# Rescheduling the attention loop: a second PSUM bank for the projection and transpose matmuls, a single value-transpose bank, and later steps for splitting, storing and filling queries and keys

A Trainium2 kernel in raw Bass, reviewed for correctness before it was run.

## The reference

~~~python
import numpy as np
import jax
import jax.numpy as jnp
def _softmax(x, axis=-1):
    return jax.nn.softmax(x, axis=axis)
def _gelu(x):
    return jax.nn.gelu(x, approximate=True)
def _silu(x):
    return jax.nn.silu(x)
def _sigmoid(x):
    return jax.nn.sigmoid(x)
def _layernorm(x, axis=-1, eps=1e-05):
    m = jnp.mean(x, axis=axis, keepdims=True)
    v = jnp.var(x, axis=axis, keepdims=True)
    return (x - m) / jnp.sqrt(v + eps)
def _scatter_add(tgt, idx, src, axis=0):
    return tgt.at[idx].add(src)
def _segment_sum(src, seg, n):
    return jax.ops.segment_sum(src, seg, n)
kernel_name = 'mk_conv_preact_d2_conv_nhwc512_r4_dd1042'
def setup_inputs(seed: int=0):
    np.random.seed(seed)
    _w = jnp.asarray
    def _rec_inputs():
        import jax
        import jax.numpy as jnp
        _gk = jax.random.key(seed)
        x = -0.0002091 + 1 * jax.random.normal(jax.random.fold_in(_gk, 1), (16, 28, 28, 128), jnp.float32)
        return x
    x = _rec_inputs()
    def _L0_conv_setup():
        import jax, jax.numpy as jnp
        import numpy as np
        from jax import lax
        NUM_GROUPS = 32
        key = jax.random.key(seed)
        kx, kw = jax.random.split(key)
        B, H, Wd, Cin = (16, 28, 28, 128)
        filters = 128
        x = jax.random.normal(kx, (B, H, Wd, Cin), dtype=jnp.float32)
        W = jax.random.normal(kw, (3, 3, Cin // NUM_GROUPS, filters), dtype=jnp.float32) * 0.05
        return {'x': x, 'W': W}
    _L0_conv_all = _L0_conv_setup()
    _L0_conv_in = {k: v for k, v in _L0_conv_all.items() if k in ('W',)}
    del _L0_conv_all
    def _L1_conv_setup():
        import jax, jax.numpy as jnp
        import numpy as np
        DIM = 128
        HEADS = 16
        HEAD_DIM = DIM // HEADS
        K = 7
        R = (K - 1) // 2
        SCALE = HEAD_DIM ** (-0.5)
        key = jax.random.key(seed)
        k0, k1, k2, k3 = jax.random.split(key, 4)
        x = jax.random.normal(k0, (8, 56, 56, DIM), jnp.float32)
        w_qkv = jax.random.normal(k1, (DIM, 3 * DIM), jnp.float32) * 0.02
        b_qkv = jnp.zeros((3 * DIM,), jnp.float32)
        rpb = jax.random.normal(k2, (HEADS, 2 * K - 1, 2 * K - 1), jnp.float32) * 0.02
        w_proj = jax.random.normal(k3, (DIM, DIM), jnp.float32) * 0.02
        b_proj = jnp.zeros((DIM,), jnp.float32)
        return {'x': x, 'w_qkv': w_qkv, 'b_qkv': b_qkv, 'rpb': rpb, 'w_proj': w_proj, 'b_proj': b_proj}
    _L1_conv_all = _L1_conv_setup()
    _L1_conv_in = {k: v for k, v in _L1_conv_all.items() if k in ('w_qkv', 'b_qkv', 'rpb', 'w_proj', 'b_proj')}
    del _L1_conv_all
    return {'x': x, 'L0_conv_W': _L0_conv_in['W'], 'L1_conv_w_qkv': _L1_conv_in['w_qkv'], 'L1_conv_b_qkv': _L1_conv_in['b_qkv'], 'L1_conv_rpb': _L1_conv_in['rpb'], 'L1_conv_w_proj': _L1_conv_in['w_proj'], 'L1_conv_b_proj': _L1_conv_in['b_proj']}
def reference(x, L0_conv_W, L1_conv_w_qkv, L1_conv_b_qkv, L1_conv_rpb, L1_conv_w_proj, L1_conv_b_proj):
    import jax
    import jax.numpy as jnp
    def _L0_conv_ref(x, W):
        import jax, jax.numpy as jnp
        import numpy as np
        from jax import lax
        NUM_GROUPS = 32
        return lax.conv_general_dilated(x, W, window_strides=(1, 1), padding='SAME', dimension_numbers=('NHWC', 'HWIO', 'NHWC'), feature_group_count=NUM_GROUPS)
    def _L1_conv_ref(x, w_qkv, b_qkv, rpb, w_proj, b_proj):
        import jax, jax.numpy as jnp
        import numpy as np
        DIM = 128
        HEADS = 16
        HEAD_DIM = DIM // HEADS
        K = 7
        R = (K - 1) // 2
        SCALE = HEAD_DIM ** (-0.5)
        B, H, W, C = x.shape
        qkv = (x @ w_qkv + b_qkv).reshape(B, H, W, 3, HEADS, HEAD_DIM)
        qkv = jnp.transpose(qkv, (3, 0, 4, 1, 2, 5))
        q, k, v = (qkv[0] * SCALE, qkv[1], qkv[2])
        start_h = jnp.clip(jnp.arange(H) - R, 0, H - K)
        start_w = jnp.clip(jnp.arange(W) - R, 0, W - K)
        qi_h = jnp.arange(H)
        qi_w = jnp.arange(W)
        logits = []
        for a in range(K):
            ih = start_h + a
            bh = ih + (K - 1) - qi_h
            for b in range(K):
                iw = start_w + b
                bw = iw + (K - 1) - qi_w
                ks = k[:, :, ih][:, :, :, iw]
                bias = rpb[:, bh][:, :, bw]
                logits.append(jnp.einsum('bnhwd,bnhwd->bnhw', q, ks) + bias[None])
        logits = jnp.stack(logits, axis=-1)
        attn = jax.nn.softmax(logits, axis=-1)
        out = jnp.zeros_like(q)
        i = 0
        for a in range(K):
            ih = start_h + a
            for b in range(K):
                iw = start_w + b
                vs = v[:, :, ih][:, :, :, iw]
                out = out + attn[..., i, None] * vs
                i += 1
        out = jnp.transpose(out, (0, 2, 3, 1, 4)).reshape(B, H, W, C)
        return out @ w_proj + b_proj
    def _gn(v, G=32, eps=1e-05):
        B_, H_, W_, C_ = v.shape
        g = v.reshape(B_, H_, W_, G, C_ // G)
        m = jnp.mean(g, axis=(1, 2, 4), keepdims=True)
        s = jnp.var(g, axis=(1, 2, 4), keepdims=True)
        return ((g - m) / jnp.sqrt(s + eps)).reshape(v.shape)
    def _ln_c(v, eps=1e-06):
        m = jnp.mean(v, axis=-1, keepdims=True)
        s = jnp.var(v, axis=-1, keepdims=True)
        return (v - m) / jnp.sqrt(s + eps)
    def _ln_t(v, eps=1e-05):
        m = jnp.mean(v, axis=-1, keepdims=True)
        s = jnp.var(v, axis=-1, keepdims=True)
        return (v - m) / jnp.sqrt(s + eps)
    def _to_tokens(v):
        B_, H_, W_, C_ = v.shape
        return v.reshape(B_, H_ * W_, C_)
    def _from_tokens(t, like):
        return t.reshape(like.shape)
    x = x + _L0_conv_ref(_gn(x), L0_conv_W)
    x = x + _L1_conv_ref(_gn(x), L1_conv_w_qkv, L1_conv_b_qkv, L1_conv_rpb, L1_conv_w_proj, L1_conv_b_proj)
    return x
_drawn_inputs = setup_inputs
def setup_inputs(seed=0):
    import zlib
    import numpy as np
    out = dict(_drawn_inputs(seed))
    spreads = {'L1_conv_b_qkv': (0.0, 0.416), 'L1_conv_b_proj': (0.0, 0.1)}
    factors = {'L1_conv_w_qkv': 8.0, 'L1_conv_rpb': 8.0, 'L1_conv_w_proj': 2.697}
    for name, (base, spread) in spreads.items():
        noise = np.random.default_rng([zlib.crc32(name.encode()), seed]).standard_normal(out[name].shape)
        drawn = base * np.exp(spread * noise) if base else spread * noise
        out[name] = jnp.asarray(drawn.astype(out[name].dtype))
    for name, factor in factors.items():
        out[name] = (out[name] * factor).astype(out[name].dtype)
    return out
~~~

## The kernel before

This version passed the check below.

Parts that the change does not touch are left out, as marked.

~~~python
from contextlib import ExitStack
import concourse.bass as bass
from concourse import mybir
IMAGES, SIDE, CH = 16, 28, 128
POS = SIDE * SIDE
HEADS, HEAD_DIM = 16, 8
WIN, REACH = 7, 3
TABLE = 2 * WIN - 1
HALF = POS // 2
HALF_ROWS = SIDE // 2
NORM_GROUP = 4
PAD = SIDE + 2
PIECES, PIECE = 7, POS // 7
PATCH = 8
ROWS_OF_PATCHES = SIDE // 2
OUTER_PATCHES = 3 * ROWS_OF_PATCHES
MIDDLE_PATCHES = ROWS_OF_PATCHES // 2
PATCHES = OUTER_PATCHES + MIDDLE_PATCHES
CHUNK_Q = PATCH * PATCHES
TILES = 16
OUTER_W, MIDDLE_W, MIDDLE_COL = 16, 10, 9
OUTER_COL = (0, SIDE - OUTER_W)
STRIP = PAD * OUTER_W
MIDDLE_AT = 2 * STRIP
VALUES = MIDDLE_AT + 320
MIDDLE_FIRST, MIDDLE_ROWS = (0, 12), 19
CHUNK_KEYS = STRIP + 192
PAIRS = ((0, 0), (0, 1), (1, 0), (1, 1), (0, 2), (2, 0))
HEAD_ROWS = len(PAIRS) * HEAD_DIM
PEAK_ROW = 2 * HEAD_ROWS
HEAD_PAIRS = HEADS // 2
WINDOWS = 14
OUTER_KINDS = (0, 1, 2, 12, 13)
NEG = -1.0e30
CHUNK_BANKS = 9
PATCH_KEYS = 80
BIAS_PATCHES = 25
# ... lines 38 to 54 left out
BIAS_COLS = 2 * HEADS * PATCH * (3 * len(OUTER_KINDS) + MIDDLE_PATCHES)
# ... lines 56 to 72 left out
PATCH_COL = ((0, 1, 5), (1, 5, 6))
LEFT, WHOLE, RIGHT = (0, 0, 0), (0, 1, 1), (1, 2, 6)
PATCH_SOURCES = [(r, source) for r in range(len(OUTER_KINDS)) for source in (LEFT, WHOLE, RIGHT)]
# ... lines 76 to 80 left out
SEL_OUTER = TABLE * OUTER_W
SEL_MIDDLE_FIRST = -4
SEL_MIDDLE = 24 * MIDDLE_W
SEL_COLS = 24 * SEL_OUTER + 4 * SEL_MIDDLE
TABLE_SPLIT = 7
TABLE_PARTS = (TABLE_SPLIT * TABLE, (TABLE - TABLE_SPLIT) * TABLE)
# ... lines 87 to 99 left out
C_ID, C_GROUP, C_HEAD, C_OUT, CONSTS = 0, 128, 256, 272, 276
# ... lines 101 to 136 left out
def build(nc, x, conv_w, w_qkv, b_qkv, rpb, w_proj, b_proj, const, window, select, out):
    F32, BF16 = mybir.dt.float32, mybir.dt.bfloat16
    ALU, ACT, AX = mybir.AluOpType, mybir.ActivationFunctionType, mybir.AxisListType
    SCALE = float(HEAD_DIM) ** -0.5
    x_mid = nc.dram_tensor("x_mid", (IMAGES, CH, POS), F32, kind="Internal").ap()
    q_parts = nc.dram_tensor("q_parts", (2, 2, len(PAIRS), HEAD_DIM, HEAD_PAIRS, 2 * CHUNK_Q), BF16, kind="Internal").ap()
    k_parts = nc.dram_tensor("k_parts", (2, 2, len(PAIRS), HEAD_DIM, HEAD_PAIRS, 2 * CHUNK_KEYS), BF16, kind="Internal").ap()
    sums = nc.dram_tensor("sums", (2, 8, 2 * CHUNK_Q), F32, kind="Internal").ap()
    ctx = ExitStack()
    with ctx:
        def sb(name, shape, dt=F32):
            return ctx.enter_context(nc.sbuf_tensor(name, shape, dt))
# ... lines 149 to 159 left out
        S = sb("S", [128, 4, 512])
        VT = sb("VT", [128, 4, 4, 64])
# ... lines 162 to 177 left out
        X = area[0][:, :].rearrange("p (i n) -> p i n", n=POS)
# ... lines 179 to 188 left out
        KP, QP = HEAD_PAIRS * CHUNK_KEYS // 2, HEAD_PAIRS * CHUNK_Q
# ... lines 190 to 195 left out
        k23 = [part(1, 5824 + i * CHUNK_KEYS, CHUNK_KEYS, BF16) for i in range(2)]
        rest = part(1, 7168, 2 * CHUNK_KEYS)
        V = [part(1, 8512 + i * VALUES, VALUES) for i in range(2)]
        qf = part(1, 11072, POS)
        qparts = [part(1, 11856 + i * CHUNK_Q, CHUNK_Q, BF16) for i in range(3)]
        KINDS = [(a, n, at, count) for a in range(2) for n, at, count in bias_kinds(a)]
        def turned_bias(k):
            return PS[:, k % 8, 0:64].bitcast(BF16)
        PS = ctx.enter_context(nc.psum_tensor("PS", [128, 8, 512], F32))
        SCORE, SUM, VALUE, PEAK, MISC = 0, 2, 4, 6, 7
        ROWS_IN = 16 * 4
        CREDIT = {"xin_kept": 2, "conv_added": 4, "weighted": 4, "selected": 2, "half": 2,
                  "value_out": 1, "summed": 1, "normed": 1, "out_done": 1}
        EACH = {"misc_in": 20, "misc_out": 20, "rows_in": 4 * ROWS_IN, "scores": 64, "biased": 64, "probs": 64,
                "weighted": 64, "selected": 64, "half": 64, "summed": 64, "qbd": 4, "peak_in": 4 * CHUNK_BANKS,
                "peak_out": 4 * CHUNK_BANKS, "value_in": 4 * WINDOWS, "value_out": 4 * WINDOWS,
                "lead": 6, "rest": 12, "second": 6, "third": 12, "k_stored": 192, "q_stored": 192,
                "sums_out": 128, "packed_in": 64, "recip": 4, "recip_out": 64, "den_in": 128, "normed": 4,
                "xa_in": 32, "xr_in": 32, "residual": 2, "out_done": 32, "xn_ready": 2}
        s = {name: ctx.enter_context(nc.semaphore("s_" + name)) for name in (
# ... lines 216 to 218 left out
        def wait(eng, name, k, j=None, each=None):
            k += CREDIT.get(name, 0)
            assert k >= 0 if j is None else k > 0, (name, k)
            eng.wait_ge(s[name], k if j is None else j * (each or EACH[name]) + k)
        ident, group = cst[:, C_ID:C_ID + 128], cst[:, C_GROUP:C_GROUP + 128]
        MEAN, RSTD = 0, 1
        INITS = 18
        SMALL_LOADS, POOL_LOADS = 16 * 5, 16 * (4 + 32 + 2 + 1)
        MISC_IMAGE, MISC_FIRST = 10, 6
        block = ctx.enter_context(nc.Block())
        MISC_QKV, MISC_PROJECT, MISC_TURN = 0, 12, 14
        SPREAD = {0: range(0, 6), 1: range(6, 11), 2: range(11, 16)}
        FIRST_BANK, RECIPROCAL, NORMALIZE, NEXT_IMAGE = 3, 4, 11, 14
        K_PIECE, Q_PIECE = CHUNK_KEYS // 2, CHUNK_Q
        LEAD = {2: ("k", 0), 3: ("k", 1), 4: ("q", 0)}
        SECOND = {6: ("k", 0), 8: ("k", 1), 10: ("q", 0)}
        REST = {3: ("k", 0), 4: ("k", 1), 5: ("k", 2), 6: ("k", 3), 7: ("q", 0), 8: ("q", 1)}
        THIRD = {9: ("k", 0), 10: ("k", 1), 11: ("k", 2), 12: ("k", 3), 14: ("q", 0), 15: ("q", 1)}
        Q, KEY, VAL = range(3)
        def misc_project(c):
            return MISC_FIRST + MISC_IMAGE * (c // 2) + (9 if c % 2 else 6 if c < 2 * IMAGES else 0)
        def misc_qkv(i, which, half):
            return (MISC_IMAGE * (i - 1) + MISC_FIRST if i else 0) + 2 * (KEY, Q, VAL).index(which) + half
        def misc_turn(i, part):
            return MISC_FIRST + MISC_IMAGE * i + (7 if i < IMAGES else 1) + part
        def new_window(n):
            w = tile_of(0, n)[4]
            return w if n == 0 or tile_of(0, n - 1)[4] != w else None
        def window_for_next(c, n):
            c, n = (c, n + 1) if n + 1 < TILES else (c + 1, 0)
# ... lines 249 to 254 left out
        def _(sp):
            for b in range(2):
                sp.dma_start(xin[b], x[b].rearrange("(k p) c -> p k c", p=PIECE)).then_inc(s[f"xin_in{b}"], 16)
            sp.dma_start(cst[:, :], const).then_inc(s["const_in"], 16)
            sp.dma_start(wqkv[:, :], w_qkv).then_inc(s["loaded"], 16)
# ... lines 260 to 264 left out
            with nc.sync.Fori(0, IMAGES // 2 - 1) as j:
                for b in range(2):
                    wait(sp, "xin_turned", b + 1, j, 2)
                    sp.dma_start(xin[b], x[2 * j + 2 + b].rearrange("(k p) c -> p k c", p=PIECE)).then_inc(s[f"xin_in{b}"], 16)
            with nc.sync.Fori(0, IMAGES // 2) as j:
                for b in range(2):
# ... lines 271 to 282 left out
            def store_queries(j, i):
                wait(sp, "third", 6 * i + 6, j)
                store_parts(q_parts[i % 2], qparts, [q for q, _ in PAIRS], "q_stored")
            def fill_queries(j, c):
                if c % 2 == 0:
                    wait(sp, "q_stored", 96 * (c // 2 + 1), j)
                for l in range(2):
                    sp.dma_start(query_rows[c % 2][HEAD_ROWS * l:HEAD_ROWS * (l + 1), :, l, :, :].rearrange("r g q t -> r g (q t)"),
                                 q_parts[c // 2 % 2, l].rearrange("s d g (a n) -> a (s d) g n", a=2)[c % 2]
                                 ).then_inc(s["rows_in"], 16)
            def fill_keys(j, c):
                if c % 2 == 0:
                    wait(sp, "k_stored", 96 * (c // 2 + 1), j)
                sp.dma_start(key_rows[c % 2][0:PEAK_ROW],
                             k_parts[c // 2 % 2].rearrange("l s d g (a n) -> a (l s d) g n", a=2)[c % 2]
                             ).then_inc(s["rows_in"], 16)
            def move_maxima(j, c):
                wait(sp, "peak_out", (c + 1) * CHUNK_BANKS, j)
                row = query_rows[c % 2][PEAK_ROW:PEAK_ROW + 1].rearrange("o g h q t -> o (g h q) t")
                sp.dma_start(row, mcol[:, :]).then_inc(s["rows_in"], 16)
            def collect_denominators(j, c):
                to = sums[(c + 1) % 2]
                wait(sp, "summed", TILES * c, j)
                for g in range(2):
                    sp.dma_start(to[4 * g:4 * g + 4, :],
# ... lines 308 to 310 left out
                sp.dma_start(packed[:, :], to.rearrange("h n -> (h n)").rearrange("(p n) -> p n", p=128)
                             ).then_inc(s["packed_in"], 16)
            def spread_reciprocals(j, c):
                to = sums[(c + 1) % 2]
                wait(sp, "recip", c + 1, j)
# ... lines 316 to 321 left out
            def store(j, i, img):
                wait(sp, "misc_out", misc_turn(i, 1) + 1, j)
                sp.dma_start(out[img].rearrange("(k p) c -> p k c", p=PIECE), ot[:, :, :]).then_inc(s["out_done"], 16)
            sp.wait_ge(s["x_mid_out"], 16 * IMAGES)
            sp.wait_ge(s["init"], INITS)
# ... lines 327 to 331 left out
            load_next(1)
            fill_queries(None, 0)
            fill_keys(None, 0)
            move_maxima(None, 0)
            sp.wait_ge(s["scores"], 1)
            with nc.sync.Fori(0, IMAGES // 2) as j:
                for c in range(4):
                    i = c // 2
                    collect_denominators(j, c)
                    fill_queries(j, c + 1)
                    spread_reciprocals(j, c)
                    fill_keys(j, c + 1)
                    if c % 2 == 0:
                        load_next((2 * j + i + 2) % IMAGES)
                        store_keys(j, i + 1)
                        move_maxima(j, c + 1)
                        store_queries(j, i + 1)
                        store(j, i, (2 * j + i + IMAGES - 1) % IMAGES)
                    else:
                        load_residual(2 * j + i)
                        move_maxima(j, c + 1)
            collect_denominators(None, 2 * IMAGES)
            spread_reciprocals(None, 2 * IMAGES)
            store(None, IMAGES, IMAGES - 1)
            wait(sp, "out_done", 16 * (IMAGES + 1))
        @block.gpsimd
        def _(pool):
            nc.gpsimd.memset(wproj[:, :, :], 0.0).then_inc(s["cleared"], 1)
            for ap, value in ((padded[0], 0.0), (padded[1], 0.0), (den[:, :], 1.0)):
                nc.gpsimd.memset(ap, value).then_inc(s["cleared"], 1)
# ... lines 362 to 384 left out
            pool.wait_ge(s["mean_in"], 2)
            nc.gpsimd.memset(yo[:, :], 0.0).then_inc(s["init"], 1)
            pool.wait_ge(s["init"], INITS)
            def add_heads(j, c, n):
                t0, count = tile_of(c % 2, n)[:2]
                T = TILES * c + n
                q = PATCH * count
                wait(pool, "selected", T + 1, j)
                if n == 0:
                    wait(pool, "normed", c, j)
                m = masked[:, n % 2, 0:8 * q].rearrange("p (g h q) -> p g h q", g=2, h=4)
                h = halves[:, n % 2, 0:4 * q].rearrange("p (g h q) -> p g h q", g=2, h=2)
# ... lines 397 to 401 left out
            def add_residual(j, i, img):
                wait(pool, "misc_out", misc_project(2 * i) + 1, j)
                wait(pool, "xr_in", 16 * (i + 1), j)
                nc.gpsimd.tensor_tensor(yo[:, :], yo[:, :], xr[:, :], ALU.add).then_inc(s["residual"], 1)
            def subtract_lead(j, i, kind, piece):
                a, h = divmod(piece, 2)
                if kind == "k":
# ... lines 409 to 411 left out
                else:
                    wait(pool, "lead", 3 * i + 3, j)
                    v, at = qf, slice(Q_PIECE * piece, Q_PIECE * (piece + 1))
                    lead = qparts[0][:, at]
                nc.gpsimd.tensor_tensor(v[:, at], v[:, at], lead, ALU.subtract).then_inc(s["rest"], 1)
            def subtract_second(j, i, kind, piece):
                a, h = divmod(piece, 2)
                if kind == "k":
# ... lines 420 to 426 left out
                nc.gpsimd.tensor_tensor(third, v, second, ALU.subtract).then_inc(s["third"], 1)
            for step in REST.values():
                subtract_lead(None, 0, *step)
            for step in THIRD.values():
                subtract_second(None, 0, *step)
            with nc.gpsimd.Fori(0, IMAGES // 2) as j:
                for c in range(4):
                    for n in range(TILES):
                        add_heads(j, c, n)
                        if c % 2 == 0 and n in REST:
                            subtract_lead(j, c // 2 + 1, *REST[n])
                        if c % 2 == 0 and n in THIRD:
                            subtract_second(j, c // 2 + 1, *THIRD[n])
                        if c % 2 == 0 and n == MISC_PROJECT + 1:
                            add_residual(j, c // 2, (2 * j + c // 2 + IMAGES - 1) % IMAGES)
            add_residual(None, IMAGES, IMAGES - 1)
        @block.scalar
        def _(act):
            with nc.scalar.Fori(0, IMAGES // 2) as j:
                for b in range(2):
                    wait(act, "xin_turned", b + 1, j, 2)
                    nc.scalar.activation(X[:, 2 * j + b, 0:448], PS[:, 2 * b, 0:448], ACT.Copy)
                    nc.scalar.activation(X[:, 2 * j + b, 448:784], PS[:, 2 * b + 1, 0:336], ACT.Copy
                                         ).then_inc(s["xin_kept"], 1)
            for k in range(2):
                act.wait_ge(s["sqrt_in"], k + 1)
                nc.scalar.activation(small[:, 4, :], small[:, 3, :], ACT.Sqrt).then_inc(s["sqrt_out"], 1)
            act.wait_ge(s["loaded"], SMALL_LOADS)
            nc.scalar.mul(bqkv[:, 0:1], bqkv[:, 0:1], SCALE).then_inc(s["init"], 1)
            for which in range(2):
                nc.scalar.activation(wqk[:, which, :].rearrange("p (l d g) -> p l d g", l=2, d=HEAD_DIM),
                                     wqkv[:, CH * which:CH * (which + 1)].rearrange("p (g l d) -> p l d g", l=2, d=HEAD_DIM),
                                     ACT.Copy).then_inc(s["init"], 1)
            def misc(j, k):
                wait(act, "misc_in", k + 1, j)
                return PS[:, MISC, 0:HALF]
            def keep(dst, src, func, **kw):
                for d, p in zip(dst, src):
                    last = nc.scalar.activation(d, p, func, **kw)
                last.then_inc(s["misc_out"], 1)
            def keep_qkv(j, i, which, half):
                p = misc(j, misc_qkv(i, which, half)).rearrange("p (r c) -> p r c", c=SIDE)
                if which == Q:
                    dst, src = [], []
                    pr = p.rearrange("p (t r) c -> p t r c", r=2)
# ... lines 472 to 503 left out
                keep(dst, src, ACT.Identity, bias=bqkv[:, which:which + 1])
            def keep_lead(j, i, kind, a):
                if kind == "k":
                    wait(act, "misc_out", misc_qkv(i, KEY, 1) + 1, j)
                    dst, src = k1[i % 2][:, CHUNK_KEYS * a:CHUNK_KEYS * (a + 1)], kf[:, a, :]
                else:
                    wait(act, "misc_out", misc_qkv(i, Q, 1) + 1, j)
                    if i:
                        wait(act, "qbd", 2 * i, j)
                    dst, src = qparts[0], qf
                nc.scalar.activation(dst, src, ACT.Copy).then_inc(s["lead"], 1)
            def keep_second(j, i, kind, a):
                if kind == "k":
                    wait(act, "rest", 6 * i + 2 * (a + 1), j)
                    dst, src = k23[0][:, CHUNK_KEYS * a:CHUNK_KEYS * (a + 1)], kf[:, a, :]
                else:
                    wait(act, "rest", 6 * i + 6, j)
                    dst, src = qparts[1], qf
                nc.scalar.activation(dst, src, ACT.Copy).then_inc(s["second"], 1)
            def keep_value(j, w):
                wait(act, "value_in", w + 1, j)
                if j is not None:
                    wait(act, "weighted", tiles_until(w - 4), j)
                nc.scalar.activation(VT[:, w % 4, :, 0:32],
                                     PS[:, VALUE + w % 2, 0:128].rearrange("p (g c) -> p g c", g=4),
                                     ACT.Copy).then_inc(s["value_out"], 1)
            def exponentials(j, c, n):
                cols = HEADS * PATCH * tile_of(c % 2, n)[1]
                wait(act, "biased", TILES * c + n + 1, j)
                nc.scalar.activation(S[:, n % 4, 0:cols], S[:, n % 4, 0:cols], ACT.Exp).then_inc(s["probs"], 1)
            def keep_projection(j, c):
                a = (c + 1) % 2
                p = misc(j, misc_project(c)).rearrange("p (q t) -> p q t", q=PATCH)
                img = yo[:, :].rearrange("p (t r c) -> p t r c", r=2, c=SIDE)
                dst, src = [], []
                for r in range(2):
                    for half in range(2):
                        dst.append(img[:, 7 * half:7 * half + 7, r, 16 * a:16 * a + 12].rearrange("p t (j c) -> p t j c", j=3))
                        src.append(p[:, 4 * r:4 * r + 4, 21 * half:21 * half + 21].rearrange("p c (t j) -> p t j c", j=3))
                    dst.append(img[:, 7 * a:7 * a + 7, r, 12:16])
                    src.append(p[:, 4 * r:4 * r + 4, OUTER_PATCHES:PATCHES].rearrange("p c t -> p t c"))
                keep(dst, src, ACT.Identity, bias=bproj[:, 0:1])
            def keep_turned(j, i, part):
                misc(j, misc_turn(i, part))
                if part == 0:
                    wait(act, "out_done", 16 * i, j)
                count = 4 - part
                keep([ot[:, 4 * part:4 * part + count, :]],
                     [PS[0:PIECE, MISC, 0:CH * count].rearrange("p (k c) -> p k c", c=CH)], ACT.Copy)
            act.wait_ge(s["init"], INITS)
            for which in (KEY, Q, VAL):
                for half in range(2):
                    keep_qkv(None, 0, which, half)
            for step in LEAD.values():
                keep_lead(None, 0, *step)
            keep_value(None, 0)
            for step in SECOND.values():
                keep_second(None, 0, *step)
            with nc.scalar.Fori(0, IMAGES // 2) as j:
                for c in range(4):
                    for n in range(TILES):
                        exponentials(j, c, n)
                        window = window_for_next(c, n)
                        if window:
                            keep_value(j, window[2])
                        if n == MISC_PROJECT:
                            keep_projection(j, c)
                        if c % 2 == 0 and MISC_QKV <= n < MISC_QKV + 6:
                            keep_qkv(j, c // 2 + 1, (KEY, Q, VAL)[(n - MISC_QKV) // 2], (n - MISC_QKV) % 2)
                        if c % 2 == 0 and n in LEAD:
                            keep_lead(j, c // 2 + 1, *LEAD[n])
                        if c % 2 == 0 and n in SECOND:
                            keep_second(j, c // 2 + 1, *SECOND[n])
                        if c % 2 == 0 and MISC_TURN <= n < MISC_TURN + 2:
                            keep_turned(j, c // 2, n - MISC_TURN)
            keep_projection(None, 2 * IMAGES)
            for part in range(2):
                keep_turned(None, IMAGES, part)
        @block.vector
        def _(dve):
            dve_steps = [0]
            def link(ins):
                dve_steps[0] += 1
                ins.then_inc(s["dve_chain"], 1)
# ... lines 588 to 592 left out
            dve.wait_ge(s["const_in"], 16)
            nc.vector.tensor_copy(identb[:, :], ident).then_inc(s["init"], 1)
            with nc.vector.Fori(0, IMAGES // 2) as j:
                for b in range(2):
                    wait(dve, "xin_kept", b + 1, j, 2)
                    for half in range(2):
                        nc.vector.bn_stats(stats[:, 2 * j + b, 6 * half:6 * half + 6],
                                           X[:, 2 * j + b, HALF * half:HALF * half + HALF]).then_inc(s["first_stats"], 1)
            def group_norm_terms(k, stats_done):
                dve.wait_ge(s["first_stats"], stats_done)
                for i in range(IMAGES):
                    last = nc.vector.bn_aggr(mv[:, i, :], stats[:, i, :].rearrange("p (h k) -> p h k", k=6))
                last.then_inc(s["mean_in"], 1)
                dve.wait_ge(s["mean_sum"], k + 1)
                link(nc.vector.tensor_scalar(small[:, MEAN, :], PS[:, PEAK, 0:IMAGES], 1.0 / NORM_GROUP, None, ALU.mult))
# ... lines 608 to 632 left out
            with nc.vector.Fori(0, IMAGES // 2) as j:
                for b in range(2):
                    for half in range(2):
                        wait(dve, "conv", 2 * b + half + 1, j, 4)
                        xh = X[:, 2 * j + b, HALF * half:HALF * half + HALF]
                        nc.vector.tensor_tensor(xh, xh, PS[:, 2 * b + half, 0:HALF], ALU.add).then_inc(s["conv_added"], 1)
                    img = (2 * j + b + 2) % IMAGES
                    normalize(inner[b], X[:, img, :], img, "padded_ready")
# ... lines 641 to 653 left out
            for k, (a, n, at, count) in enumerate(KINDS):
# ... lines 655 to 658 left out
                for part in range(3):
                    for r in range(2):
# ... lines 661 to 665 left out
                        if part < 2:
                            dve_steps[0] += 1
                            last.then_inc(s["dve_chain"], 1)
                        elif r:
                            last.then_inc(s["table_kept"], 1)
                    if part < 2:
                        dve.wait_ge(s["dve_chain"], dve_steps[0])
            dve.wait_ge(s["table_kept"], len(KINDS))
            def place_patches(k):
# ... lines 675 to 678 left out
                for b, i in slots:
                    last = nc.vector.tensor_copy(biasp[:, b, i, :].rearrange("p (r c) -> p r c", c=MIDDLE_W), src)
                last.then_inc(s["placed"], 1)
            for k, (r, (a, j0, _)) in enumerate(PATCH_SOURCES):
                if k >= 8:
# ... lines 684 to 697 left out
            def next_image(j, i, img):
                wait(dve, "xa_in", 16 * (i + 1), j)
                if i:
                    wait(dve, "misc_in", misc_qkv(i - 1, VAL, 1) + 1, j)
                normalize(xn[:, :].rearrange("p (r c) -> p r c", c=SIDE), xa[:, :], img, "xn_ready")
            def spread(j, c, heads):
# ... lines 704 to 711 left out
                if heads[-1] == HEADS - 1:
                    last.then_inc(s["qbd"], 1)
            def maxima(j, c, b):
                first, count, _ = patch_bank(c % 2, b)
# ... lines 716 to 719 left out
            def add_bias(j, c, n):
                cols = HEADS * PATCH * tile_of(c % 2, n)[1]
                T = TILES * c + n
# ... lines 723 to 727 left out
            def select_heads(j, c, n):
                q = PATCH * tile_of(c % 2, n)[1]
                T = TILES * c + n
# ... lines 731 to 739 left out
            def divide(j, c):
                wait(dve, "den_in", 32 * (c + 1), j)
                wait(dve, "misc_in", misc_project(c - 1) + 1, j)
                nc.vector.tensor_tensor(normed[:, :], sel[:, (c + 1) % 2, :, :, :].rearrange("p g q t -> p (g q t)"),
                                        den[:, :], ALU.mult).then_inc(s["normed"], 1)
            next_image(None, 0, 0)
            spread(None, 0, range(HEADS))
# ... lines 747 to 750 left out
            with nc.vector.Fori(0, IMAGES // 2) as j:
                for c in range(4):
                    for n in range(TILES):
                        add_bias(j, *((c, n + 1) if n + 1 < TILES else (c + 1, 0)))
                        if n:
                            select_heads(j, c, n - 1)
                        elif c:
                            select_heads(j, c - 1, TILES - 1)
                        if n in SPREAD:
                            spread(j, c + 1, SPREAD[n])
                        if FIRST_BANK <= n < FIRST_BANK + CHUNK_BANKS:
                            maxima(j, c + 1, n - FIRST_BANK)
                        if c % 2 == 1 and n == NEXT_IMAGE:
                            next_image(j, c // 2 + 2, (2 * j + c // 2 + 2) % IMAGES)
                        if n == RECIPROCAL:
                            invert(j, c)
                        if n == NORMALIZE:
                            divide(j, c)
                        if c == 3 and n == TILES - 1:
                            select_heads(j, c, n)
            invert(None, 2 * IMAGES)
            divide(None, 2 * IMAGES)
        @block.tensor
        def _(pe):
            mm = nc.tensor.matmul
            pe.wait_ge(s["const_in"], 16)
            with nc.tensor.Fori(0, IMAGES // 2) as j:
                for b in range(2):
                    pe.wait_ge(s[f"xin_in{b}"], j * 16 + 16)
                    wait(pe, "xin_kept", b - 1, j, 2)
                    for k in range(PIECES):
                        o = PS[:, 2 * b + k // 4, PIECE * (k % 4):PIECE * (k % 4) + PIECE]
                        last = nc.tensor.transpose(o, xin[b][:, k, :], cst[0:PIECE, C_ID:C_ID + PIECE])
                    last.then_inc(s["xin_turned"], 1)
            def group_sums(k):
                pe.wait_ge(s["mean_in"], k + 1)
                mm(PS[:, PEAK, 0:IMAGES], group, mv[:, :, 0], start=True, stop=True).then_inc(s["mean_sum"], 1)
                pe.wait_ge(s["var_in"], k + 1)
                mm(PS[:, PEAK, 0:IMAGES], group, small[:, 2, :], start=True, stop=True).then_inc(s["var_sum"], 1)
            group_sums(0)
            with nc.tensor.Fori(0, IMAGES // 2) as j:
                for b in range(2):
                    pe.wait_ge(s["padded_ready"], j * 2 + b + 1)
                    image = padded[b].rearrange("p (r c) -> p r c", c=PAD)
                    for half in range(2):
                        wait(pe, "conv_added", 2 * b + half - 3, j, 4)
                        for tap in range(9):
                            r, c = tap // 3 + HALF_ROWS * half, tap % 3
                            last = mm(PS[:, 2 * b + half, 0:HALF], wconv[:, tap, :], image[:, r:r + HALF_ROWS, c:c + SIDE],
                                      start=tap == 0, stop=tap == 8)
                        last.then_inc(s["conv"], 1)
            group_sums(1)
            pe.wait_ge(s["table_split"], 2)
            for k, (a, n, at, count) in enumerate(KINDS):
# ... lines 805 to 809 left out
                for bank in range(4):
                    for r in range(2):
                        for j in range(count):
                            o = PS[:, 4 * (k % 2) + bank, 48 * (r * count + j):48 * (r * count + j) + 48]
                            first = selection_at(a, n, 4 * r + bank, j)
                            for i in range(2):
                                last = mm(o, chosen[i][0:TABLE_PARTS[i], first:first + 128], tparts[i],
                                          start=i == 0, stop=i == 1)
                last.then_inc(s["table_picked"], 1)
            pe.wait_ge(s["table_kept"], len(KINDS))
            for k in range(len(PATCH_SOURCES)):
                pe.wait_ge(s["rounded"], k + 1)
                if k >= 8:
                    pe.wait_ge(s["placed"], k - 7)
                nc.tensor.transpose(turned_bias(k), biasb[k % 8], identb[:, :]).then_inc(s["turned"], 1)
            def project_qkv(j, i, which, half):
                k = misc_qkv(i, which, half)
                if which == KEY and half == 0:
                    wait(pe, "xn_ready", i + 1, j)
                if k:
                    wait(pe, "misc_out", k, j)
                weights = wqk[:, which, :] if which < VAL else wqkv[:, CH * VAL:CH * (VAL + 1)]
                mm(PS[:, MISC, 0:HALF], weights, xn[:, HALF * half:HALF * half + HALF],
                   start=True, stop=True).then_inc(s["misc_in"], 1)
            def turn_values(j, c, n, w):
                if n == 0 and c % 2 == 0:
                    wait(pe, "misc_out", misc_qkv(c // 2, VAL, 1) + 1, j)
                if w:
                    wait(pe, "value_out", w - 1, j)
                key = tile_of(c % 2, n)[3]
                nc.tensor.transpose(PS[:, VALUE + w % 2, 0:128], V[c // 2 % 2][:, key:key + 128], ident
                                    ).then_inc(s["value_in"], 1)
            def score_tile(j, c, n):
                a, T = c % 2, TILES * c + n
                t0, count, key = tile_of(a, n)[:3]
                if n == 0:
                    wait(pe, "rows_in", ROWS_IN * (c + 1), j)
                if T > 1:
                    wait(pe, "biased", T - 1, j)
                cols = 2 * PATCH * count
                for g in range(HEAD_PAIRS):
                    last = mm(PS[:, SCORE + n % 2, cols * g:cols * (g + 1)], key_rows[a][0:PEAK_ROW + 1, g, key:key + 128],
                              query_rows[a][0:PEAK_ROW + 1, g, :, :, t0:t0 + count], start=True, stop=True)
                last.then_inc(s["scores"], 1)
            def patch_scores(j, c, b):
                a = c % 2
# ... lines 856 to 865 left out
                for i in range(count):
                    key, col, width = patch_keys(a, first + i)
                    rows = keys[:, key:key + 8 * width].rearrange("p (r c) -> p r c", c=width)
                    last = mm(PS[:, PEAK, PATCH_KEYS * i:PATCH_KEYS * (i + 1)], queries[:, :, first + i],
                              rows[:, :, col:col + MIDDLE_W], start=False, stop=i == count - 1)
                last.then_inc(s["peak_in"], 1)
            def weigh(j, c, n):
                T = TILES * c + n
# ... lines 874 to 877 left out
                if new_window(n) is not None:
                    wait(pe, "value_out", w + 1, j)
                wait(pe, "selected", T - 1, j)
                for g in range(4):
                    at = q * (g // 2)
                    last = mm(PS[64 * (g % 2):64 * (g % 2) + 64, SUM + n % 2, at:at + q], VT[:, w % 4, g, :],
                              S[:, n % 4, q * g:q * (g + 1)], start=True, stop=True)
                last.then_inc(s["weighted"], 1)
            def project_out(j, c):
                k = misc_project(c)
                wait(pe, "normed", c + 1, j)
                wait(pe, "misc_out", k, j)
                for g in range(2):
                    last = mm(PS[:, MISC, 0:CHUNK_Q], wproj[:, g, :], normed[:, CHUNK_Q * g:CHUNK_Q * (g + 1)],
                              start=g == 0, stop=g == 1)
                last.then_inc(s["misc_in"], 1)
            def turn_image(j, i, part):
                k = misc_turn(i, part)
                if part == 0:
                    wait(pe, "residual", i + 1, j)
                wait(pe, "misc_out", k, j)
                for p in range(4 - part):
                    at = PIECE * (4 * part + p)
                    last = nc.tensor.transpose(PS[0:PIECE, MISC, CH * p:CH * p + CH], yo[:, at:at + PIECE], ident)
                last.then_inc(s["misc_in"], 1)
            pe.wait_ge(s["init"], INITS)
            pe.wait_ge(s["cleared"], 4)
            pe.wait_ge(s["loaded"], SMALL_LOADS)
            pe.wait_ge(s["pool_loaded"], POOL_LOADS)
            for which in (KEY, Q, VAL):
                for half in range(2):
                    project_qkv(None, 0, which, half)
            turn_values(None, 0, 0, 0)
            for b in range(CHUNK_BANKS):
# ... lines 912 to 914 left out
            with nc.tensor.Fori(0, IMAGES // 2) as j:
                for c in range(4):
                    for n in range(TILES):
                        score_tile(j, *((c, n + 2) if n + 2 < TILES else (c + 1, n + 2 - TILES)))
                        window = window_for_next(c, n)
                        if window:
                            turn_values(j, *window)
                        if FIRST_BANK <= n < FIRST_BANK + CHUNK_BANKS:
                            patch_scores(j, c + 1, n - FIRST_BANK)
                        if n == MISC_PROJECT:
                            project_out(j, c)
                        if c % 2 == 0 and MISC_QKV <= n < MISC_QKV + 6:
                            project_qkv(j, c // 2 + 1, (KEY, Q, VAL)[(n - MISC_QKV) // 2], (n - MISC_QKV) % 2)
                        if c % 2 == 0 and MISC_TURN <= n < MISC_TURN + 2:
                            turn_image(j, c // 2, n - MISC_TURN)
                        weigh(j, c, n)
            project_out(None, 2 * IMAGES)
            for part in range(2):
                turn_image(None, IMAGES, part)
def kernel(x, L0_conv_W, L1_conv_w_qkv, L1_conv_b_qkv, L1_conv_rpb, L1_conv_w_proj, L1_conv_b_proj):
    import numpy as np
    import concourse.bacc as bacc
    from concourse.bass_utils import run_bass_kernel_spmd
    given = {
# ... lines 939 to 945 left out
    aps = [nc.dram_tensor(n, a.shape, mybir.dt.from_np(a.dtype), kind="ExternalInput").ap() for n, a in given.items()]
    out = nc.dram_tensor("out", (IMAGES, POS, CH), mybir.dt.float32, kind="ExternalOutput").ap()
# ... lines 948 to 951 left out
~~~

## The change

The shared "misc" PSUM slot (QKV projections, output projections and image transposes) becomes two banks alternating on `k % 2`, so TensorE can start one use while ScalarE evacuates the previous one. The bank comes from the value transposes, which drop to one bank, and PEAK moves to bank 5. ScalarE's evacuations run one tile after the matmul that feeds them. The remaining work of an image is spread over a step count that crosses into its odd chunk, and the sync queue is reordered so maxima and reciprocals are not held up by the later stores.

~~~diff
--- before.py
+++ after.py
@@ -201,9 +201,9 @@
         KINDS = [(a, n, at, count) for a in range(2) for n, at, count in bias_kinds(a)]
         def turned_bias(k):
             return PS[:, k % 8, 0:64].bitcast(BF16)
         PS = ctx.enter_context(nc.psum_tensor("PS", [128, 8, 512], F32))
-        SCORE, SUM, VALUE, PEAK, MISC = 0, 2, 4, 6, 7
+        SCORE, SUM, VALUE, PEAK, MISC = 0, 2, 4, 5, 6
         ROWS_IN = 16 * 4
         CREDIT = {"xin_kept": 2, "conv_added": 4, "weighted": 4, "selected": 2, "half": 2,
                   "value_out": 1, "summed": 1, "normed": 1, "out_done": 1}
         EACH = {"misc_in": 20, "misc_out": 20, "rows_in": 4 * ROWS_IN, "scores": 64, "biased": 64, "probs": 64,
@@ -225,16 +225,16 @@
         INITS = 18
         SMALL_LOADS, POOL_LOADS = 16 * 5, 16 * (4 + 32 + 2 + 1)
         MISC_IMAGE, MISC_FIRST = 10, 6
         block = ctx.enter_context(nc.Block())
-        MISC_QKV, MISC_PROJECT, MISC_TURN = 0, 12, 14
+        MISC_QKV, MISC_PROJECT, MISC_TURN = 0, 11, 15
         SPREAD = {0: range(0, 6), 1: range(6, 11), 2: range(11, 16)}
-        FIRST_BANK, RECIPROCAL, NORMALIZE, NEXT_IMAGE = 3, 4, 11, 14
+        FIRST_BANK, RECIPROCAL, NORMALIZE, NEXT_IMAGE, RESIDUAL = 3, 4, 10, 30, 13
         K_PIECE, Q_PIECE = CHUNK_KEYS // 2, CHUNK_Q
-        LEAD = {2: ("k", 0), 3: ("k", 1), 4: ("q", 0)}
-        SECOND = {6: ("k", 0), 8: ("k", 1), 10: ("q", 0)}
-        REST = {3: ("k", 0), 4: ("k", 1), 5: ("k", 2), 6: ("k", 3), 7: ("q", 0), 8: ("q", 1)}
-        THIRD = {9: ("k", 0), 10: ("k", 1), 11: ("k", 2), 12: ("k", 3), 14: ("q", 0), 15: ("q", 1)}
+        LEAD = {3: ("k", 0), 4: ("k", 1), 5: ("q", 0)}
+        SECOND = {7: ("k", 0), 9: ("k", 1), 11: ("q", 0)}
+        REST = {4: ("k", 0), 5: ("k", 1), 6: ("k", 2), 7: ("k", 3), 8: ("q", 0), 9: ("q", 1)}
+        THIRD = {10: ("k", 0), 11: ("k", 1), 12: ("k", 2), 14: ("k", 3), 15: ("q", 0), 16: ("q", 1)}
         Q, KEY, VAL = range(3)
         def misc_project(c):
             return MISC_FIRST + MISC_IMAGE * (c // 2) + (9 if c % 2 else 6 if c < 2 * IMAGES else 0)
         def misc_qkv(i, which, half):
@@ -337,18 +337,21 @@
             with nc.sync.Fori(0, IMAGES // 2) as j:
                 for c in range(4):
                     i = c // 2
                     collect_denominators(j, c)
-                    fill_queries(j, c + 1)
-                    spread_reciprocals(j, c)
-                    fill_keys(j, c + 1)
                     if c % 2 == 0:
+                        fill_queries(j, c + 1)
+                        spread_reciprocals(j, c)
+                        fill_keys(j, c + 1)
                         load_next((2 * j + i + 2) % IMAGES)
+                        move_maxima(j, c + 1)
                         store_keys(j, i + 1)
-                        move_maxima(j, c + 1)
+                    else:
                         store_queries(j, i + 1)
+                        spread_reciprocals(j, c)
+                        fill_keys(j, c + 1)
+                        fill_queries(j, c + 1)
                         store(j, i, (2 * j + i + IMAGES - 1) % IMAGES)
-                    else:
                         load_residual(2 * j + i)
                         move_maxima(j, c + 1)
             collect_denominators(None, 2 * IMAGES)
             spread_reciprocals(None, 2 * IMAGES)
@@ -432,13 +435,14 @@
             with nc.gpsimd.Fori(0, IMAGES // 2) as j:
                 for c in range(4):
                     for n in range(TILES):
                         add_heads(j, c, n)
-                        if c % 2 == 0 and n in REST:
-                            subtract_lead(j, c // 2 + 1, *REST[n])
-                        if c % 2 == 0 and n in THIRD:
-                            subtract_second(j, c // 2 + 1, *THIRD[n])
-                        if c % 2 == 0 and n == MISC_PROJECT + 1:
+                        step = n + TILES * (c % 2)
+                        if step in REST:
+                            subtract_lead(j, c // 2 + 1, *REST[step])
+                        if step in THIRD:
+                            subtract_second(j, c // 2 + 1, *THIRD[step])
+                        if step == RESIDUAL:
                             add_residual(j, c // 2, (2 * j + c // 2 + IMAGES - 1) % IMAGES)
             add_residual(None, IMAGES, IMAGES - 1)
         @block.scalar
         def _(act):
@@ -458,9 +462,9 @@
                                      wqkv[:, CH * which:CH * (which + 1)].rearrange("p (g l d) -> p l d g", l=2, d=HEAD_DIM),
                                      ACT.Copy).then_inc(s["init"], 1)
             def misc(j, k):
                 wait(act, "misc_in", k + 1, j)
-                return PS[:, MISC, 0:HALF]
+                return PS[:, MISC + k % 2, 0:HALF]
             def keep(dst, src, func, **kw):
                 for d, p in zip(dst, src):
                     last = nc.scalar.activation(d, p, func, **kw)
                 last.then_inc(s["misc_out"], 1)
@@ -524,9 +528,9 @@
                 wait(act, "value_in", w + 1, j)
                 if j is not None:
                     wait(act, "weighted", tiles_until(w - 4), j)
                 nc.scalar.activation(VT[:, w % 4, :, 0:32],
-                                     PS[:, VALUE + w % 2, 0:128].rearrange("p (g c) -> p g c", g=4),
+                                     PS[:, VALUE, 0:128].rearrange("p (g c) -> p g c", g=4),
                                      ACT.Copy).then_inc(s["value_out"], 1)
             def exponentials(j, c, n):
                 cols = HEADS * PATCH * tile_of(c % 2, n)[1]
                 wait(act, "biased", TILES * c + n + 1, j)
@@ -543,14 +547,15 @@
                     dst.append(img[:, 7 * a:7 * a + 7, r, 12:16])
                     src.append(p[:, 4 * r:4 * r + 4, OUTER_PATCHES:PATCHES].rearrange("p c t -> p t c"))
                 keep(dst, src, ACT.Identity, bias=bproj[:, 0:1])
             def keep_turned(j, i, part):
-                misc(j, misc_turn(i, part))
+                k = misc_turn(i, part)
+                misc(j, k)
                 if part == 0:
                     wait(act, "out_done", 16 * i, j)
                 count = 4 - part
                 keep([ot[:, 4 * part:4 * part + count, :]],
-                     [PS[0:PIECE, MISC, 0:CH * count].rearrange("p (k c) -> p k c", c=CH)], ACT.Copy)
+                     [PS[0:PIECE, MISC + k % 2, 0:CH * count].rearrange("p (k c) -> p k c", c=CH)], ACT.Copy)
             act.wait_ge(s["init"], INITS)
             for which in (KEY, Q, VAL):
                 for half in range(2):
                     keep_qkv(None, 0, which, half)
@@ -565,18 +570,20 @@
                         exponentials(j, c, n)
                         window = window_for_next(c, n)
                         if window:
                             keep_value(j, window[2])
-                        if n == MISC_PROJECT:
+                        step = n + TILES * (c % 2)
+                        if n == MISC_PROJECT + 1:
                             keep_projection(j, c)
-                        if c % 2 == 0 and MISC_QKV <= n < MISC_QKV + 6:
-                            keep_qkv(j, c // 2 + 1, (KEY, Q, VAL)[(n - MISC_QKV) // 2], (n - MISC_QKV) % 2)
-                        if c % 2 == 0 and n in LEAD:
-                            keep_lead(j, c // 2 + 1, *LEAD[n])
-                        if c % 2 == 0 and n in SECOND:
-                            keep_second(j, c // 2 + 1, *SECOND[n])
-                        if c % 2 == 0 and MISC_TURN <= n < MISC_TURN + 2:
-                            keep_turned(j, c // 2, n - MISC_TURN)
+                        if MISC_QKV < step <= MISC_QKV + 6:
+                            k = step - 1 - MISC_QKV
+                            keep_qkv(j, c // 2 + 1, (KEY, Q, VAL)[k // 2], k % 2)
+                        if MISC_TURN < step <= MISC_TURN + 2:
+                            keep_turned(j, c // 2, step - 1 - MISC_TURN)
+                        if step in LEAD:
+                            keep_lead(j, c // 2 + 1, *LEAD[step])
+                        if step in SECOND:
+                            keep_second(j, c // 2 + 1, *SECOND[step])
             keep_projection(None, 2 * IMAGES)
             for part in range(2):
                 keep_turned(None, IMAGES, part)
         @block.vector
@@ -759,9 +766,9 @@
                         if n in SPREAD:
                             spread(j, c + 1, SPREAD[n])
                         if FIRST_BANK <= n < FIRST_BANK + CHUNK_BANKS:
                             maxima(j, c + 1, n - FIRST_BANK)
-                        if c % 2 == 1 and n == NEXT_IMAGE:
+                        if n + TILES * (c % 2) == NEXT_IMAGE:
                             next_image(j, c // 2 + 2, (2 * j + c // 2 + 2) % IMAGES)
                         if n == RECIPROCAL:
                             invert(j, c)
                         if n == NORMALIZE:
@@ -825,20 +832,20 @@
             def project_qkv(j, i, which, half):
                 k = misc_qkv(i, which, half)
                 if which == KEY and half == 0:
                     wait(pe, "xn_ready", i + 1, j)
-                if k:
-                    wait(pe, "misc_out", k, j)
+                if k > 1:
+                    wait(pe, "misc_out", k - 1, j)
                 weights = wqk[:, which, :] if which < VAL else wqkv[:, CH * VAL:CH * (VAL + 1)]
-                mm(PS[:, MISC, 0:HALF], weights, xn[:, HALF * half:HALF * half + HALF],
+                mm(PS[:, MISC + k % 2, 0:HALF], weights, xn[:, HALF * half:HALF * half + HALF],
                    start=True, stop=True).then_inc(s["misc_in"], 1)
             def turn_values(j, c, n, w):
                 if n == 0 and c % 2 == 0:
                     wait(pe, "misc_out", misc_qkv(c // 2, VAL, 1) + 1, j)
                 if w:
-                    wait(pe, "value_out", w - 1, j)
+                    wait(pe, "value_out", w, j)
                 key = tile_of(c % 2, n)[3]
-                nc.tensor.transpose(PS[:, VALUE + w % 2, 0:128], V[c // 2 % 2][:, key:key + 128], ident
+                nc.tensor.transpose(PS[:, VALUE, 0:128], V[c // 2 % 2][:, key:key + 128], ident
                                     ).then_inc(s["value_in"], 1)
             def score_tile(j, c, n):
                 a, T = c % 2, TILES * c + n
                 t0, count, key = tile_of(a, n)[:3]
@@ -885,21 +892,21 @@
                 last.then_inc(s["weighted"], 1)
             def project_out(j, c):
                 k = misc_project(c)
                 wait(pe, "normed", c + 1, j)
-                wait(pe, "misc_out", k, j)
+                wait(pe, "misc_out", k - 1, j)
                 for g in range(2):
-                    last = mm(PS[:, MISC, 0:CHUNK_Q], wproj[:, g, :], normed[:, CHUNK_Q * g:CHUNK_Q * (g + 1)],
+                    last = mm(PS[:, MISC + k % 2, 0:CHUNK_Q], wproj[:, g, :], normed[:, CHUNK_Q * g:CHUNK_Q * (g + 1)],
                               start=g == 0, stop=g == 1)
                 last.then_inc(s["misc_in"], 1)
             def turn_image(j, i, part):
                 k = misc_turn(i, part)
                 if part == 0:
                     wait(pe, "residual", i + 1, j)
-                wait(pe, "misc_out", k, j)
+                wait(pe, "misc_out", k - 1, j)
                 for p in range(4 - part):
                     at = PIECE * (4 * part + p)
-                    last = nc.tensor.transpose(PS[0:PIECE, MISC, CH * p:CH * p + CH], yo[:, at:at + PIECE], ident)
+                    last = nc.tensor.transpose(PS[0:PIECE, MISC + k % 2, CH * p:CH * p + CH], yo[:, at:at + PIECE], ident)
                 last.then_inc(s["misc_in"], 1)
             pe.wait_ge(s["init"], INITS)
             pe.wait_ge(s["cleared"], 4)
             pe.wait_ge(s["loaded"], SMALL_LOADS)
@@ -922,12 +929,13 @@
                         if FIRST_BANK <= n < FIRST_BANK + CHUNK_BANKS:
                             patch_scores(j, c + 1, n - FIRST_BANK)
                         if n == MISC_PROJECT:
                             project_out(j, c)
-                        if c % 2 == 0 and MISC_QKV <= n < MISC_QKV + 6:
-                            project_qkv(j, c // 2 + 1, (KEY, Q, VAL)[(n - MISC_QKV) // 2], (n - MISC_QKV) % 2)
-                        if c % 2 == 0 and MISC_TURN <= n < MISC_TURN + 2:
-                            turn_image(j, c // 2, n - MISC_TURN)
+                        step = n + TILES * (c % 2)
+                        if MISC_QKV <= step < MISC_QKV + 6:
+                            project_qkv(j, c // 2 + 1, (KEY, Q, VAL)[(step - MISC_QKV) // 2], (step - MISC_QKV) % 2)
+                        if MISC_TURN <= step < MISC_TURN + 2:
+                            turn_image(j, c // 2, step - MISC_TURN)
                         weigh(j, c, n)
             project_out(None, 2 * IMAGES)
             for part in range(2):
                 turn_image(None, IMAGES, part)
~~~

## The check

The check is the build for the chip, then a run in the instruction-level simulator with its race detector on. The run must end, and the outputs must be finite and agree with the reference within bounds. The ways it can end:

A. it passes
B. a data race: two accesses to the same memory (SBUF, PSUM or DRAM) that nothing orders, a PSUM bank conflict among them
C. a semaphore race: a wait that different increments can meet, or an increment or clear that is not ordered with a wait and can change what the wait sees
D. deadlock or hang: instructions wait on each other for ever, whether the build finds the cycle, the simulator stops, or the run times out
E. NaN or inf turns up in an output or on the way
F. wrong values: finite, but they differ from the reference by more than the check allows
G. a read of memory that was never written or still holds another tile's data, or an access out of bounds
H. the build refuses the kernel: no space, an operand or instruction that the hardware rules do not allow, or a check of the builder such as low-precision accumulation
I. the chip stops the program with an error

## The review, before the run

**Misc banks 6 and 7.** TensorE writes `PS[:, MISC + k % 2, ...]` and ScalarE reads the same expression.
- Per image the indices from `6+10i` are qkv +0..+5, project +6, turns +7 and +8, odd project +9.
- TensorE issues them at steps 0–5, 11, 15, 16 and 27. ScalarE drains them at 1–6, 12, 16, 17 and 28, in the same order.
- Each trip adds 20, which is even, so parity survives the hardware loop.
- Use k waits for `misc_out >= k - 1`, so use k-2, the previous owner of the bank, is drained. The tail uses 166, 167 and 168 obey this too.
- The weaker wait exposes no data. `yo` is guarded by `residual`, V by its own `misc_out` wait, `normed` by `normed` and `misc_in`.

**First use of bank 6.** Bias patch k=14 used bank 6 and k=7 used bank 7. `project_qkv(None, 0, ...)` first waits for INITS and `xn_ready`. VectorE raises `xn_ready` in `next_image`, after the patch-placement code in program order. The elided end of that placement is the least visible link. Use k=1 needs no `misc_out` wait because bank 7 is untouched by k=0.

**Value bank 4.** `wait(pe, "value_out", w, j)` with credit 1 means windows 0..w-1 are drained, which is right for one bank. The window drained at ScalarE tile n-1 sits before that tile's misc work. At this wait TensorE at tile n therefore needs ScalarE's misc work only through tile n-2, which needs TensorE only through n-3. No cycle.

**PEAK on bank 5.** It overlaps neither VALUE nor MISC. The table phase still covers both the old and the new PEAK bank with k=1.

**Sync queue, even chunk.** TensorE tile 14 waits for 64 `rows_in` per chunk: two query fills, keys, maxima. `move_maxima` now precedes `store_keys`. That matters because key third 3 is at pool step 14, which needs TensorE tile 14; the old order would have deadlocked. In the new order all 64 counts are issued first.

**Sync queue, odd chunk.**
- `store_queries` waits for the sixth third, at pool step 16 (odd tile 0).
- `spread_reciprocals` follows, in time for `divide` at tile 10 and `project_out` at 11.
- `fill_queries` comes after the store and waits on `q_stored`.
- `store` waits for the turn drained at step 17, and maxima at tile 11 precede tile 14. No back edge.

**Reuse of `qparts`, `qf` and `k23`.** Stores of image i+1 are complete (`q_stored`, `k_stored`) before fills of chunk 2i+2 are issued. Those fills raise `rows_in`, which gates the scores and so ScalarE's and the pool's writes for the next image. `keep_lead` for queries also waits for `qbd`. DRAM parts alternate by image parity.

**Splitting steps.** ScalarE lead 3, 4, 5 follows qkv drains 1–4. Rest is 4–9, second is 7, 9, 11 and third is 10–12, 14–16. ScalarE tile 11 needs pool step 9, hence VectorE tile 10 and TensorE tile 9, all earlier. Orders within `lead`, `rest`, `second` and `third` are unchanged, so the counts hold.

**`yo`, `xr`, `ot`.** Projection drains at 12, residual at 13, turns at 15 and 16. The next `yo` write at 28 follows `misc_in` of the odd project, after both turns. `load_residual` follows `store`, which implies the residual read is done. `ot` is protected by `out_done`.

**Other.** `NEXT_IMAGE` 30 is the old odd tile 14. The QKV and output projection shapes stay at 392 columns, within a bank. Arithmetic is unchanged.

Least trust: the moved bank roles at the hand-over from the bias phase, then the long `q_stored` to `rows_in` chain. Both close on visible waits and queue order.

A 0.86, B 0.05, C 0.02, D 0.04, E 0.005, F 0.01, G 0.01, H 0.003, I 0.002

Forecast: A

## The result

The version passed the check.

## Which parts matter

Each of these was run through the same check:

- the change without its part at lines 829 to 840 (from `if k:`) of the kernel before: read memory that it had not written, or went out of bounds ("RuntimeError: Attempt to read data for psum tensor PS (id: 1) accessed memory that's partially uninitialized")
- the change without its part at lines 889 to 929 (from `wait(pe, "misc_out", k, j)`) of the kernel before: read memory that it had not written, or went out of bounds ("RuntimeError: Attempt to read data for psum tensor PS (id: 1) accessed memory that's partially uninitialized")

## Why

**Misc banks 6 and 7: writer and reader must agree.** `project_qkv`, `project_out` and `turn_image` write `PS[:, MISC + k % 2, ...]` (the turns on partitions `0:PIECE`). `misc` and `keep_turned` read the same bank from the same k. Both runs with a part left out break this agreement.

- Without lines 829 to 840, the QKV matmuls all go to bank 6 while ScalarE alternates. Use k=1 then reads within columns 0 to 391 of bank 7. In the printed lines only the bias phase had written bank 7: `turned_bias` covers columns 0 to 63, and the table picks cover a width that depends on left-out counts. The recorded error, a partially uninitialised read of `PS`, fits this. The part also holds the `turn_values` edits, so the run does not test those alone.
- Without lines 889 to 929, `turn_image` writes bank 6. In the first loop trip, `misc_turn(0, 0)` is 13, so `keep_turned` at step 16 reads bank 7 over `CH*4` = 512 columns. No printed write reaches columns 480 to 511 there: the QKV matmuls end at column 391, and the table picks come as `2 * count` blocks of 48 columns, of which at most ten fit in a bank. The old loop test `c % 2 == 0 and MISC_TURN <= n < MISC_TURN + 2` with `MISC_TURN` at 15 would also never issue the second turn. The recorded failure is the read, not a hang.

**Reuse of a misc bank.** Use k waits for `misc_out >= k - 1`, so use k-2, the last owner of its bank, is drained. Bank choice is made in Python from a k that omits the loop index. It stays right only because `EACH` gives 20 uses per trip, an even number. An odd count would put the last use of one trip and the first use of the next in the same bank, and the wait would not cover that owner (not run). Waiting only for `misc_out >= k - 2` would let TensorE overwrite an undrained bank (not run).

**Value bank 4.** The value banks fell from two to one, and the wait rose from `w - 1` to `w`. With the credit of 1, it means windows 0 to w-1 are copied out. The old wait on one bank would let a transpose land on a window still being read (not run).

**Order on the sync queue.** In the even chunk `move_maxima` now stands before `store_keys`. On TensorE at tile 14, `score_tile` of the next chunk stands before `weigh` of tile 14 and waits for `rows_in`, which includes the maxima. On the pool at step 14, `add_heads` for tile 14 stands before the fourth key third. `add_heads` waits for `selected`, which by the role of `select_heads` needs that `weigh` (its waits are left out). With the old order, the maxima would queue behind the key store. If `store_keys` waits for the fourth third (its lines are left out), sync waits for the pool, the pool for TensorE through VectorE, and TensorE for sync. That order was not run with the new steps.

**The shared image buffer `yo`.** The even projection drains at step 12, the residual is added at 13, and the turns read at 15 and 16. The next write, at step 28, waits for the odd projection's `misc_in`. TensorE raises that after both turns.

**Split and store of the next image.** The steps in `LEAD`, `REST`, `SECOND` and `THIRD` moved later but kept their order, so counts such as `6 * i + 6` still match. `store_queries` moved to the odd chunk, after the sixth third at step 16.

**Not settled.** No run isolates the weaker `misc_out` waits, the value wait, the sync order or the moved `PEAK` bank. For these only the pass of the whole and the printed lines speak.

## On a chip

The pass does not show that the new schedule is faster, and nothing shown measures it. The Trainium skill's page "PSUM — Partial Sum Buffer" says two engines on one bank and quadrant at once raise a collision error on the chip, so the alternating banks rest on the semaphore waits holding at real timing. The same page says a matmul without the first-of-group flag adds wherever a written bit is already set; the `start=False` matmuls in `patch_scores` now use bank 5, and the lines before them are left out.

## The review in hindsight

The forecast was right. The deciding step was the first one: "TensorE writes `PS[:, MISC + k % 2, ...]` and ScalarE reads the same expression", followed by the step lists for both engines and "parity survives the hardware loop". Both runs with a part left out fail where that agreement is undone.

The value-bank step was also sound: it read `value_out` with its credit as windows 0 to w-1 drained.

One claim is stated more firmly than the printed text allows: "the old order would have deadlocked". The body of `store_keys` is left out, so its wait on the fourth key third is inferred, and no run tried the old order with the new steps. The reasoning from pool step 14 to TensorE tile 14 is otherwise supported by the printed order, apart from the waits of `select_heads`, which are left out.

The review gave least trust to the hand-over from the bias phase and to the long store chain. The runs do not probe the store chain. The hand-over matters to them in that bank 7 was only partly written before its first misc use.

## What to carry to other kernels

When one PSUM slot becomes two alternating banks, list every writer and every reader and check that each takes its bank from the same counter. Both runs that left some writers on one fixed bank failed with a read of unwritten PSUM. Compare the width of each read with everything written to that bank before: a wide reader can expose a missed writer in the simulator, while a reader no wider than the earlier writes through the same tensor, such as `PS` here, would get stale values without that error. The PSUM page of the Trainium skill adds that engines must be kept apart by bank and quadrant, so check the reuse wait against the last owner of the same bank.
